# A change to a kernel

A Trainium2 kernel in raw Bass. Each change is traced through the code before it is run; then its result is given, and at the end why.

## The inputs

The reference program's inputs, by name, type and shape:

~~~text
L0_attn_x: float32 [16, 512, 256]
L0_attn_Wr: float32 [256, 256]
L0_attn_Wk: float32 [256, 256]
L0_attn_Wv: float32 [256, 256]
L0_attn_Wo: float32 [256, 256]
L0_attn_W1: float32 [1024, 256]
L0_attn_b1: float32 [1024]
L0_attn_W2: float32 [256, 1024]
L0_attn_b2: float32 [256]
L0_attn_ln1_g: float32 [256]
L0_attn_ln1_b: float32 [256]
L0_attn_ln2_g: float32 [256]
L0_attn_ln2_b: float32 [256]
L0_ffn_We: float32 [8, 256, 256]
L0_ffn_be: float32 [8, 256]
L0_ffn_Wg: float32 [256, 8]
L0_ffn_bg: float32 [8]
~~~

## The kernel

This version passes the check below. Parts that the changes do not touch are left out, as marked.

~~~python
import itertools
from contextlib import ExitStack
import concourse.bass as bass
from concourse import mybir
F32 = mybir.dt.float32
F32R = mybir.dt.float32r
U32 = mybir.dt.uint32
ALU = mybir.AluOpType
ACT = mybir.ActivationFunctionType
P = 128
B, T, D, F, E = 16, 512, 256, 1024, 8
STEPS = 16
N = STEPS * B
CHUNKS = T // STEPS
TILES = N // P
DK = D // P
FK = F // P
# ... lines 18 to 25 left out
COL_H2 = COL_H1 + FK * B
# ... lines 27 to 29 left out
LAG_Y = 1
LAG_S = 3
LAG_Z = 5
LAG_M = 6
LAG_F = 7
LIF_BEATS = CHUNKS + 4
FIRST_STEADY = LAG_F
LAST_FULL = CHUNKS - 1 + LAG_Y
LAST_BEAT = CHUNKS - 1 + LAG_F
FIRST_TAIL = CHUNKS + LAG_S
C_B1, C_B2, C_G1, C_BE1 = 0, FK, FK + DK, FK + 2 * DK
C_BG = C_BE1 + DK
C_IOTA = C_BG + TILES * E
C_ID = C_IOTA + E
C_G2 = C_ID + P
C_BE2 = C_G2 + D
C_BEXP = C_BE2 + TILES * D
C_ALL = C_BEXP + D
PIECE = DK * D
PIECE0 = DK * (D + E)
W1_PIECES = DK * F // PIECE
W2_PIECES = FK * D // PIECE
PIECES = W1_PIECES + W2_PIECES + E
RAW_SLOTS = 6
WARM = 5
BRIDGE = 14
BRIDGE_ATTN, BRIDGE_T, BRIDGE_W1 = 46, 4, 8
BRIDGE_Y = 12
TERM_SLOTS = E - 2
ROW_HH, ROW_LH, ROW_HL = 0, 32, 64
STACK = ROW_HL + E
STEADY = dict(y=(0, 1, 2, 3, 4), y_low=5, z_sum=5, spikes_h1=(), fin_sum=5,
              gate=(6, 7, 8, 9, 10, 11, 12, 13, 14, 15, 17, 19), add_e0=(18, 22),
              ln1_sum=8, ln1_stats=(9, 9), ln1_aggr=10, ln1_norm=12, x1_low=19,
# ... lines 64 to 83 stand in the diff
        self.k = k
    @property
    def edge(self):
        return self.k < FIRST_STEADY or self.k > LAST_FULL
    @property
    def split_y(self):
        return self.k >= FIRST_STEADY and self.has(LAG_RKV)
    @property
    def late(self):
        return self.k > LAST_FULL
    @property
    def ahead(self):
        return self.late and Beat(self.k - 1).late and self.has(LAG_S)
    @property
    def tail(self):
        return self.k >= FIRST_TAIL
    @property
    def last_m(self):
        return self.k == LAST_BEAT - LAG_F + LAG_M
    @property
    def early(self):
        return self.k < FIRST_STEADY
    @property
    def dve_spikes(self):
        return FK if self.edge else 0
    def value(self, per, lag, add=0):
        return per * (self.k - lag) + add
    def has(self, lag):
        return 0 <= self.k - lag < CHUNKS + (lag == LAG_X)
    def lif(self):
        return 0 <= self.k < LIF_BEATS
    def chunk(self, lag):
        return self.value(1, lag)
    def slot(self, lag, slots):
        return (self.k - lag) % slots
    def fills(self, add=0):
        done = lambda lag: min(max(self.k - lag, 0), CHUNKS)
        return 3 * done(LAG_RKV) + 4 * done(LAG_Y) + done(LAG_S) + add
    def w2_fills(self):
        return self.fills(-4 if Beat(self.k - 1).has(LAG_Y) else 0)
    def loads(self, lag, slots):
        return 16 * ((self.k - lag) // slots + 1)
def some(n):
    return n > 0
def build(nc, x_T, x_tok, w_rkv, w_o, w_1, w_2, w_e0, w_e, consts, out):
    with ExitStack() as ctx:
        def sb(name, shape, dt=F32):
            return ctx.enter_context(nc.sbuf_tensor(name, shape, dt))
        def sem(name):
            return ctx.enter_context(nc.semaphore(name))
# ... lines 134 to 138 left out
        w2_hi, w2_lo = sb("w2_hi", [P, FK * D], F32R), sb("w2_lo", [P, FK * D], F32R)
# ... lines 140 to 151 left out
        xa = sb("xa", [P, TILES, D])
# ... lines 153 to 156 left out
        x1n = sb("x1n", [P, TILES, D])
        x1 = sb("x1", [P, 4, DK, N])
        x1_hi, x1_lo = sb("x1_hi", [P, DK, N], F32R), sb("x1_lo", [P, DK, N], F32R)
        s1 = sb("s1", [P, FK, N], F32R)
# ... lines 161 to 166 left out
        odd_sum = sb("odd_sum", [P, 2, TILES, D])
        acc = sb("acc", [P, 2, TILES, D])
        res = sb("res", [P, TILES, D])
# ... lines 170 to 176 left out
        gate = sb("gate", [P, 2, TILES, E])
        gate_parts = sb("gate_parts", [P, TILES, STACK], F32R)
        gate_T = sb("gate_T", [STACK, TILES, P], F32R)
        stats = [sb(f"stats{i}", [P, TILES, 6]) for i in range(4)]
        mv = [sb(f"mv{i}", [P, TILES, 2]) for i in range(4)]
        veps = [sb(f"veps{i}", [P, TILES]) for i in range(4)]
        shift = [sb(f"shift{i}", [P, TILES]) for i in range(4)]
        rstd = [sb(f"rstd{i}", [P, TILES]) for i in range(4)]
        ps_proj = ctx.enter_context(nc.psum_tensor("ps_proj", [P, 2, 2, N], F32))
        ps_attn = ctx.enter_context(nc.psum_tensor("ps_attn", [P, 2, 256], F32))
        ps_zx = ctx.enter_context(nc.psum_tensor("ps_zx", [P, 2, 256], F32))
        ps_e0 = ctx.enter_context(nc.psum_tensor("ps_e0", [P, TILES, 512], F32))
        ps_e = ctx.enter_context(nc.psum_tensor("ps_e", [P, 2, TILES, D], F32))
        consts_loaded = sem("consts_loaded")
        wrkv_loaded = [sem(f"wrkv_loaded{f}") for f in range(3)]
        wrkv_hi_ready, wrkv_lo_ready = sem("wrkv_hi_ready"), sem("wrkv_lo_ready")
        x_hi_ready, x_lo_ready = sem("x_hi_ready"), sem("x_lo_ready")
        xt_lowered = sem("xt_lowered")
        bias_hi_ready, bias_lo_ready = sem("bias_hi_ready"), sem("bias_lo_ready")
        wo_loaded, wo_hi_ready, wo_lo_ready = sem("wo_loaded"), sem("wo_hi_ready"), sem("wo_lo_ready")
        y_hi_ready, y_lo_ready = sem("y_hi_ready"), sem("y_lo_ready")
        raw_loaded = [sem(f"raw_loaded{i}") for i in range(RAW_SLOTS)]
        split_hi, w1_low_ready, low_written = sem("split_hi"), sem("w1_low_ready"), sem("low_written")
        raw_lowered = [sem(f"raw_lowered{i}") for i in range(RAW_SLOTS)]
        xt_loaded = [sem("xt_loaded0"), sem("xt_loaded1")]
        xa_loaded, xb_loaded = sem("xa_loaded"), sem("xb_loaded")
        out_stored = sem("out_stored")
        vec_set, pool_set = sem("vec_set"), sem("pool_set")
        proj_filled, proj_read = sem("proj_filled"), sem("proj_read")
        lif = sem("lif")
        state_steps = sem("state_steps")
        y_steps, attn_done, ln1_steps = sem("y_steps"), sem("attn_done"), sem("ln1_steps")
        x1n_ready, x1T_done, x1_ready = sem("x1n_ready"), sem("x1T_done"), sem("x1_ready")
        x1_hi_ready, x1_lo_ready = sem("x1_hi_ready"), sem("x1_lo_ready")
        s1_ready = sem("s1_ready")
        z_ready, zT_done, xb_ready = sem("z_ready"), sem("zT_done"), sem("xb_ready")
        ln2_steps, ln3_steps = sem("ln2_steps"), sem("ln3_steps")
        x3T_done, x3_hi_ready, x3_lo_ready = sem("x3T_done"), sem("x3_hi_ready"), sem("x3_lo_ready")
        rstd_ready = [sem(f"rstd_ready{i}") for i in range(4)]
        e0_done, expert_done = sem("e0_done"), sem("expert_done")
        gate_steps, gexp_ready = sem("gate_steps"), sem("gexp_ready")
        gateT_done, gateT_ready, bias_done = sem("gateT_done"), sem("gateT_ready"), sem("bias_done")
        e0_added, term_ready = sem("e0_added"), sem("term_ready")
        first_added, last_added, second_added = sem("first_added"), sem("last_added"), sem("second_added")
        even_added, odd_added = sem("even_added"), sem("odd_added")
        fin_steps, x3_ready, res_ready = sem("fin_steps"), sem("x3_ready"), sem("res_ready")
        Y_STEPS, LN1_STEPS, LN2_STEPS, LN3_STEPS, GATE_STEPS, FIN_STEPS = 2, 6, 8, 5, 15, 7
        ADDED = 16 * (E // 2 - 1)
        GATES_DONE = 13
        def experts_of(fill):
            if fill == E - 2:
                return (E - 1,), range(TILES)
# ... lines 229 to 234 left out
                s = slice(p * PIECE, (p + 1) * PIECE)
                return w_1[:, s], w1_hi[:, s], w1_lo[:, s], PIECE
            p -= W1_PIECES
            if p < W2_PIECES:
                s = slice(p * PIECE, (p + 1) * PIECE)
                return w_2[:, s], w2_hi[:, s], w2_lo[:, s], PIECE
            p -= W2_PIECES
            if p == 0:
                return w_e0, we0_hi[:, :], we0_lo[:, :], PIECE0
            return w_e[p - 1], we_hi[:, p - 1, :], we_lo[:, p - 1, :], PIECE
        def pieces_in(k):
            per = {-2: range(0, 4), -1: range(4, 6), 0: range(6, 9), 1: range(9, 12), 2: range(12, 15), 3: range(15, 16)}
            return per.get(k, range(0))
        def negated(p):
            return p >= W1_PIECES
        def lowered_in(k):
            return [p for p in pieces_in(k - 1) if negated(p)]
        def bias_bank(k):
            return ps_attn if Beat(k).late else ps_zx
        def expert_bank(b, fill):
            if not b.tail:
                return ps_e[:, (b.slot(LAG_M, 2) * (E - 1) + fill) % 2]
            i = ((E - 1) * (b.k - FIRST_TAIL) + fill) % 4
# ... lines 258 to 264 stand in the diff
        block = ctx.enter_context(nc.Block())
        @block.sync
        def _(sp):
            def load_xt(b):
                if some(b.value(1, LAG_X + 1)):
                    sp.wait_ge(x_lo_ready, b.value(1, LAG_X + 1))
                s = b.slot(LAG_X, 2)
                sp.dma_start(xt[:, s], x_T[b.chunk(LAG_X)]).then_inc(xt_loaded[s], 16)
            def beat(b):
                if b.has(LAG_X) and b.k != LAG_X + 1:
                    load_xt(b)
                if b.k == LAG_X:
                    for f in range(3):
                        sp.dma_start(wrkv_raw[:, f, :], w_rkv[f]).then_inc(wrkv_loaded[f], 16)
                for p in pieces_in(b.k):
                    src, _, _, n = pieces_of(p)
                    if p >= RAW_SLOTS and not negated(p - RAW_SLOTS):
                        sp.wait_ge(w1_low_ready, p - RAW_SLOTS + 1)
                    if p >= RAW_SLOTS and negated(p - RAW_SLOTS):
                        sp.wait_ge(low_written, p - RAW_SLOTS - W1_PIECES + 1)
                    sp.dma_start(term[:, p % RAW_SLOTS, 0:n], src).then_inc(raw_loaded[p % RAW_SLOTS], 16)
                if b.k == LAG_X:
                    load_xt(Beat(LAG_X + 1))
                    sp.dma_start(cst[:], consts).then_inc(consts_loaded, 16)
                    sp.dma_start(wo[:], w_o).then_inc(wo_loaded, 16)
                if b.has(LAG_Y - 1):
                    if some(b.value(LN1_STEPS, LAG_Y, 1)):
                        sp.wait_ge(ln1_steps, b.value(LN1_STEPS, LAG_Y, 1))
                    sp.dma_start(xa[:], x_tok[b.chunk(LAG_Y - 1)]).then_inc(xa_loaded, 16)
                if b.has(LAG_Z - 1):
                    if some(b.value(LN2_STEPS, LAG_Z, LN2_STEPS)):
# ... lines 296 to 300 left out
        def _(pe):
# ... lines 302 to 309 left out
            def proj_bank(b, fill):
                if some(b.fills(fill - 1)):
# ... lines 312 to 327 left out
            def attn(b):
                pe.wait_ge(y_steps, b.value(Y_STEPS, LAG_Y, Y_STEPS))
                if some(b.value(DK, LAG_Y)):
                    pe.wait_ge(x1_ready, b.value(DK, LAG_Y))
                if some(b.value(1, LAG_M)):
# ... lines 333 to 353 left out
            def x1_T(b):
                pe.wait_ge(x1n_ready, b.value(1, LAG_Y, 1))
                transpose4(ps_attn, lambda k, j: x1n[:, j, k * P:(k + 1) * P], x1T_done)
# ... lines 357 to 359 left out
            def w2(b, fill):
                bank = proj_bank(b, fill)
                pe.wait_ge(s1_ready, b.value(FK, LAG_S, FK))
                for e in range(DK):
                    for ft in range(FK):
                        for part, wp in enumerate((w2_hi, w2_lo)):
                            c = ft * D + e * P
                            mm = pe.matmul(ps_proj[:, bank, e, :], wp[:, c:c + P], s1[:, ft, :],
                                           start=(ft == 0 and part == 0), stop=(ft == FK - 1 and part == 1))
# ... lines 369 to 393 left out
            def expert0(b):
                pe.wait_ge(x3_lo_ready, b.value(1, LAG_M, 1))
                if some(b.value(2, LAG_M)):
# ... lines 397 to 402 left out
            def expert(b, fill):
                if b.tail and (b.k > FIRST_TAIL or fill > 1):
                    if b.k == FIRST_TAIL and fill < 4:
                        pe.wait_ge(proj_read, b.fills())
                    elif b.last_m and fill == E - 2:
# ... lines 408 to 410 left out
                elif some(b.value(E - 1, LAG_M, fill - 1)):
# ... lines 412 to 420 left out
            def gates_T(b):
                pe.wait_ge(gate_steps, b.value(GATE_STEPS, LAG_M, GATE_STEPS))
                if Beat(b.k - 1).late:
                    pe.wait_ge(fin_steps, b.value(FIN_STEPS, LAG_F, 1))
# ... lines 425 to 436 left out
            def z_T(b):
                pe.wait_ge(z_ready, b.value(2, LAG_Z, 2))
                if Beat(b.k - 1).late:
                    pe.wait_ge(x3_lo_ready, b.value(1, LAG_Z))
                elif b.has(LAG_F):
                    pe.wait_ge(fin_steps, b.value(FIN_STEPS, LAG_F, 1))
# ... lines 443 to 450 left out
            def tail(b):
# ... lines 452 to 466 left out
                after = Beat(b.k + 1)
# ... lines 468 to 470 left out
            def beat(b):
                edge = b.edge
                if b.tail:
                    if b.has(LAG_M):
                        tail(b)
                    return
                if b.k == LAG_S + 1:
                    pe.wait_ge(x1_ready, b.value(DK, LAG_Y))
                    bridge(ps_attn[:, 0, :], BRIDGE_Y)
                if b.has(LAG_Z) and edge and b.k < FIRST_STEADY:
                    z_T(b)
                if b.has(LAG_M) and b.k > LAG_M and not Beat(b.k - 1).late:
                    expert0(b)
                if b.has(LAG_Z) and edge and b.k > FIRST_STEADY:
                    z_T(b)
                if b.has(LAG_RKV) and not edge:
# ... lines 487 to 494 left out
                if b.has(LAG_Z) and not edge:
                    z_T(b)
                fill = 0
                if b.has(LAG_RKV):
                    for f in range(3):
                        if f == 2 or edge:
# ... lines 501 to 506 left out
                if b.has(LAG_Y) and b.early:
# ... lines 508 to 510 left out
                if b.has(LAG_S) and b.ahead:
                    for part in (0, 1):
                        expert(b, part)
                if b.has(LAG_S):
                    if b.k == LAG_S:
# ... lines 516 to 518 left out
                if b.has(LAG_M) and not b.early and not b.ahead:
                    expert(b, 0)
                if b.has(LAG_Y) and not b.early:
                    x1_T(b)
                if b.has(LAG_M) and not b.early:
                    for part in ((2,) if b.ahead else (1, 2)):
                        expert(b, part)
                if b.has(LAG_Y):
# ... lines 527 to 529 left out
                    if b.has(LAG_Z) and b.early:
                        x3_T(b)
                    w1(b, fill, (2, 3))
                if b.k == LAG_M - 1:
                    pe.wait_ge(low_written, PIECES - W1_PIECES)
                    expert0(Beat(LAG_M))
                    for part in (0, 1):
                        expert(Beat(LAG_M), part)
                if b.has(LAG_M):
                    for part in ((2, 3) if b.early else (3,)):
                        expert(b, part)
                if b.has(LAG_Z) and not b.early and not b.late:
                    x3_T(b)
                if b.has(LAG_M):
# ... lines 544 to 548 left out
                    after = Beat(b.k + 1)
                    if b.late and not after.tail:
                        expert0(after)
                    biases(b)
                    if b.late and after.tail:
# ... lines 554 to 558 left out
        def _(act):
# ... lines 560 to 576 left out
            def read_x1(b):
                slot = b.slot(LAG_Y, 4)
                if b.has(LAG_M) and not b.early:
                    read_expert(b, 0)
                act.wait_ge(x1T_done, b.value(1, LAG_Y, 1))
                if some(b.value(2, LAG_Y + 4, 2)):
                    act.wait_ge(z_ready, b.value(2, LAG_Y + 4, 2))
                if some(b.fills()):
# ... lines 585 to 590 left out
            def read_expert(b, fill):
                act.wait_ge(expert_done, b.value(E - 1, LAG_M, fill + 1))
                experts, tiles = experts_of(fill)
                bank = expert_bank(b, fill)
                for e in experts:
                    if e == 1:
                        if some(b.value(FIN_STEPS, LAG_M + 1)):
                            act.wait_ge(fin_steps, b.value(FIN_STEPS, LAG_M + 1))
                    elif some(b.value(ADDED, LAG_M + 1, 16 * (e // 2))):
                        act.wait_ge(odd_added if e % 2 else even_added, b.value(ADDED, LAG_M + 1, 16 * (e // 2)))
                if fill == 0:
                    act.wait_ge(gate_steps, b.value(GATE_STEPS, LAG_M, GATES_DONE))
                for e in experts:
                    for j in tiles:
                        dst = odd_sum[:, b.slot(LAG_M, 2), j, :] if e == 1 else term[:, e - 2, j * D:(j + 1) * D]
                        src = bank[:, e - experts[0] if len(experts) == 2 else j, :]
                        last = nc.scalar.activation(dst, src, ACT.Identity,
                                                    scale=gate[:, b.slot(LAG_M, 2), j, e:e + 1])
                last.then_inc(term_ready, 1)
# ... lines 610 to 622 left out
            def read_x3(b):
                act.wait_ge(x3T_done, b.value(1, LAG_Z, 1))
                if some(b.value(E - 1, LAG_Z + 2, E - 1)):
# ... lines 626 to 631 left out
            def high_y(b):
                if some(b.value(1, LAG_Y)):
                    act.wait_ge(attn_done, b.value(1, LAG_Y))
                copy(y_hi[:], y).then_inc(y_hi_ready, 1)
            def weight_low(p):
                _, _, lo, n = pieces_of(p)
                act.wait_ge(raw_lowered[p % RAW_SLOTS], 16 * ((p - W1_PIECES) // RAW_SLOTS + 1))
                negative(lo, term[:, p % RAW_SLOTS, 0:n]).then_inc(low_written, 1)
            def norm_x1(b):
                act.wait_ge(ln1_steps, b.value(LN1_STEPS, LAG_Y, LN1_STEPS))
                normalised(0, x1n, x1n).then_inc(x1n_ready, 1)
            def norm_x3(b):
                act.wait_ge(ln3_steps, b.value(LN3_STEPS, LAG_Z, LN3_STEPS))
                if b.has(LAG_M):
                    act.wait_ge(e0_added, b.value(2, LAG_M, 2))
                if some(b.value(1, LAG_Z)):
                    act.wait_ge(x3T_done, b.value(1, LAG_Z))
                normalised(2, x3, w).then_inc(x3_ready, 1)
            def weigh(b):
                act.wait_ge(gate_steps, b.value(GATE_STEPS, LAG_M, 7))
                nc.scalar.activation(gexp[:], gdiff[:], ACT.Exp).then_inc(gexp_ready, 1)
            def turned_gates(b):
                act.wait_ge(gateT_done, b.value(1, LAG_M, 1))
                if some(b.value(1, LAG_M)):
                    act.wait_ge(bias_done, b.value(1, LAG_M))
                copy(gate_T[:], ps_attn[0:STACK, :, 0:P]).then_inc(gateT_ready, 1)
            def leave(b):
                act.wait_ge(fin_steps, b.value(FIN_STEPS, LAG_F, FIN_STEPS))
                normalised(3, res_of(b), res_of(b)).then_inc(res_ready, 1)
                act.wait_ge(res_ready, b.value(1, LAG_F, 1))
                act.dma_start(out[b.chunk(LAG_F)], res_of(b)[:]).then_inc(out_stored, 16)
            def tail(b):
                if b.has(LAG_M):
# ... lines 665 to 680 stand in the diff
                    leave(b)
            def beat(b):
                if b.tail:
                    tail(b)
                    return
                if b.k == LAG_M:
                    act.wait_ge(low_written, PIECES - W1_PIECES)
                fill = 0
                if b.split_y:
                    act.wait_ge(y_steps, b.value(Y_STEPS, LAG_Y, Y_STEPS))
                    high_y(b)
                if b.has(LAG_RKV):
                    if b.has(LAG_Y):
                        act.wait_ge(y_steps, b.value(Y_STEPS, LAG_Y, Y_STEPS))
                    for f in range(3):
                        to_lif(b, f, 2 * f * B, 2, None)
                        if b.has(LAG_Y) and b.early and f == (0 if b.k == LAG_Y else 1):
                            norm_x1(b)
                        if b.k == LAG_RKV and f < 2:
                            for p in pieces_in(LAG_X)[1 + 2 * f:3 + 2 * f]:
                                weight_high(p)
                    fill += 3
                if b.has(LAG_M):
# ... lines 704 to 708 left out
                if b.has(LAG_Y) and not b.early:
                    norm_x1(b)
                if b.has(LAG_Y) and b.early and b.k > LAG_Y:
# ... lines 712 to 714 left out
                if b.has(LAG_M) and b.early:
                    for part in (0, 1):
                        read_expert(b, part)
                if b.ahead:
                    for part in (0, 1):
                        read_expert(b, part)
                if b.has(LAG_S):
# ... lines 722 to 725 left out
                if b.has(LAG_Z) and b.early:
                    norm_x3(b)
                if b.has(LAG_Y) and not b.early:
                    read_x1(b)
                elif b.has(LAG_M) and not b.early and not b.ahead:
                    read_expert(b, 0)
                if b.has(LAG_M) and not b.early and not b.ahead:
                    read_expert(b, 1)
                if b.has(LAG_Y):
                    if b.has(LAG_S):
                        act.wait_ge(s1_ready, b.value(FK, LAG_S, FK))
# ... lines 737 to 740 left out
                if b.has(LAG_Z) and b.early:
                    read_x3(b)
                if b.has(LAG_M) and not b.early:
                    read_expert(b, 2)
# ... lines 745 to 748 left out
                if b.has(LAG_Z) and not b.early:
# ... lines 750 to 752 left out
                if b.has(LAG_M):
                    for part in ((2, 3) if b.early else (3,)):
                        read_expert(b, part)
# ... lines 756 to 758 left out
                    act.wait_ge(wo_loaded, 16)
                    copy(wo_hi[:], wo[:]).then_inc(wo_hi_ready, 1)
                    act.wait_ge(consts_loaded, 16)
                    negative(bias_stack[:], bias_raw).then_inc(bias_hi_ready, 1)
                if b.has(LAG_Z) and not b.early and not b.late:
                    read_x3(b)
                if b.has(LAG_M):
                    turned_gates(b)
                if b.k == LAG_X:
                    split_x(b)
                    for f in range(3):
                        act.wait_ge(wrkv_loaded[f], 16)
                        negative(wrkv_hi[:, f, :], wrkv_raw[:, f, :]).then_inc(wrkv_hi_ready, 1)
                if not b.has(LAG_Y):
                    for p in pieces_in(b.k)[:1 if b.k == LAG_X else E]:
                        weight_high(p)
                if b.has(LAG_X) and b.k > LAG_X + 1:
                    low_x(b)
                if b.has(LAG_M):
                    for part in (4, 5, 6):
                        read_expert(b, part)
                        if part == 4 and b.has(LAG_Z) and b.late:
                            read_x3(b)
                if b.has(LAG_F):
                    leave(b)
            run_beats(beat)
            act.wait_ge(out_stored, 16 * CHUNKS)
        @block.vector
        def _(dve):
            v = nc.vector
            def spikes_view(slot, tile, tiles):
                return U[:, slot, :, tile * B:(tile + tiles) * B]
            def lif_part(b, c0, c1):
                s = b.k % 2
                done = lif
                before = b.value(2 * STEPS, 0)
                def membrane(t):
                    if some(before + 2 * t):
                        dve.wait_ge(done, before + 2 * t)
                    v.scalar_tensor_tensor(out=U[:, s, t, c0:c1], in0=V[:, c0:c1], scalar=0.5,
                                           in1=U[:, s, t, c0:c1], op0=ALU.mult, op1=ALU.add).then_inc(done, 1)
                def reset(t):
                    dve.wait_ge(done, before + 2 * t + 1)
                    u = U[:, s, t, c0:c1]
                    v.scalar_tensor_tensor(out=V[:, c0:c1], in0=u, scalar=THRESHOLD, in1=u,
                                           op0=ALU.is_lt, op1=ALU.mult).then_inc(done, 1)
                return membrane, reset
            def after(sem_, per, lag, b, n):
                dve.wait_ge(sem_, b.value(per, lag, n))
            def z_sum(b, k):
                if k == 0:
                    if some(b.value(1, LAG_Z)):
                        dve.wait_ge(zT_done, b.value(1, LAG_Z))
# ... lines 812 to 817 left out
            def state_step(b, n):
                batch, part = divmod(n, 2 + BATCH)
                steps = slice(BATCH * batch, BATCH * (batch + 1))
                if some(b.value(STATE_STEPS, 0, n)):
# ... lines 822 to 827 left out
                elif part == 1:
# ... lines 829 to 831 left out
                else:
                    t = BATCH * batch + part - 2
                    if t == 0 and some(b.value(Y_STEPS, LAG_Y, Y_STEPS)):
# ... lines 835 to 838 left out
            def state_in_lif(b, slot):
                if not 0 <= b.k < CHUNKS:
# ... lines 841 to 844 left out
                elif slot >= 7 and batch < STEPS // BATCH - 1 and part < 2 + BATCH:
                    state_step(b, (2 + BATCH) * batch + part)
            def y_stage(b, step):
                if step < STATE_TAIL:
                    state_step(Beat(b.k - LAG_Y), STATE_STEPS - STATE_TAIL + step)
                    return
                after(state_steps, STATE_STEPS, LAG_Y, b, STATE_STEPS)
                if some(b.value(1, LAG_Y)):
# ... lines 853 to 868 left out
            def ln1_sum(b):
                dve.wait_ge(attn_done, b.value(1, LAG_Y, 1))
                dve.wait_ge(xa_loaded, b.value(16, LAG_Y, 16))
                if some(b.value(1, LAG_Y)):
                    dve.wait_ge(x1T_done, b.value(1, LAG_Y))
                v.tensor_tensor(x1n[:], xa[:], ps_attn[:], ALU.add).then_inc(ln1_steps, 1)
            def ln2_scale(b, j):
                if j == 0 and some(b.value(1, LAG_Z)):
# ... lines 877 to 882 left out
            def x1_low(b):
                dve.wait_ge(x1_ready, b.value(DK, LAG_Y, DK))
                dve.wait_ge(x1_hi_ready, b.value(DK, LAG_Y, DK))
                if some(b.fills()):
# ... lines 887 to 889 left out
            def x3_low(b):
                dve.wait_ge(x3_hi_ready, b.value(1, LAG_Z, 1))
                s = b.slot(LAG_Z, 2)
                if some(b.value(E - 1, LAG_Z + 2, E - 1)):
# ... lines 894 to 896 left out
            def gate_stage(b, step):
# ... lines 898 to 911 left out
                if step == 3:
                    chain(5)
                    v.tensor_copy(top_atf[:], top_at[:, :, 0:2]).then_inc(gate_steps, 1)
                    if some(b.value(1, LAG_M)):
# ... lines 916 to 937 left out
                if step == 9:
                    chain(12)
                    if some(b.value(E - 1, LAG_M + 2, E - 1)):
# ... lines 941 to 943 left out
                if step == 10:
                    chain(GATES_DONE)
                    if some(b.value(1, LAG_M)):
# ... lines 947 to 954 left out
            def add_e0(b, j):
                if j == 0:
                    dve.wait_ge(gate_steps, b.value(GATE_STEPS, LAG_M, GATES_DONE))
                    if some(b.value(FIN_STEPS, LAG_M + 1)):
                        dve.wait_ge(fin_steps, b.value(FIN_STEPS, LAG_M + 1))
                v.scalar_tensor_tensor(out=acc[:, b.slot(LAG_M, 2), j, :], in0=ps_e0[:, j, 0:D],
                                       scalar=gate[:, b.slot(LAG_M, 2), j, 0:1], in1=x3[:, j, :],
                                       op0=ALU.mult, op1=ALU.add).then_inc(e0_added, 1)
            def add_expert(b, fill):
# ... lines 964 to 966 left out
                total = acc[:, b.slot(LAG_M, 2)]
# ... lines 968 to 971 left out
                if fill == E - 2:
                    for j in tiles:
                        v.scalar_tensor_tensor(out=res_of(Beat(b.k + 1))[:, j, :], in0=bank[:, j, :],
                                               scalar=gate[:, b.slot(LAG_M, 2), j, experts[0]:experts[0] + 1],
                                               in1=total[:, j, :], op0=ALU.mult, op1=ALU.add).then_inc(fin_steps, 1)
                    return
                j, = tiles
                for n, e in enumerate(experts):
                    if n > 0:
                        dve.wait_ge(first_added, fill - 1)
                    op = v.scalar_tensor_tensor(out=total[:, j, :], in0=bank[:, n, :],
                                                scalar=gate[:, b.slot(LAG_M, 2), j, e:e + 1], in1=total[:, j, :],
                                                op0=ALU.mult, op1=ALU.add)
                    if n == 0:
                        op.then_inc(first_added, 1)
                op.then_inc(last_added, 1)
            def fin_stage(b, step):
                chain = lambda n: after(fin_steps, FIN_STEPS, LAG_F, b, n)
                if step == 0:
                    dve.wait_ge(bias_done, b.value(1, LAG_F, 1))
                    dve.wait_ge(term_ready, b.value(E - 1, LAG_F, E - 1))
                    last_term = term[:, E - 3, 0:PIECE].rearrange("p (j d) -> p j d", j=TILES)
                    v.tensor_tensor(last_term, last_term, bias_bank(b.k - 1)[:], ALU.add).then_inc(fin_steps, 1)
# ... lines 995 to 1003 stand in the diff
                        if b.k == LAST_BEAT or j == 0:
                            chain(2 if b.k < LAST_BEAT else j + 1)
                        bn_stats(3, j, res_of(b)[:, j, :], fin_steps)
                if step == 3:
                    if b.k == LAST_BEAT:
                        dve.wait_ge(res_ready, b.value(1, LAG_F))
                    bn_aggr(b, 3, fin_steps, FIN_STEPS, LAG_F, 4)
                if step == 4:
                    mean_shift(b, 3, fin_steps, LAG_F)
            def split_w1(b, slot):
                if slot >= 0 and slot % 8 == 5 and slot // 8 < len(pieces_in(b.k - 1)):
                    p = pieces_in(b.k - 1)[slot // 8]
                    if not negated(p):
                        _, hi, lo, n = pieces_of(p)
                        dve.wait_ge(split_hi, p + 1)
                        v.tensor_tensor(lo, term[:, p % RAW_SLOTS, 0:n], hi.bitcast(F32),
                                        ALU.subtract).then_inc(w1_low_ready, 1)
            def x_low_second():
                dve.wait_ge(x_hi_ready, 2)
                v.scalar_tensor_tensor(out=x_lo[:], in0=xt[:, 1], scalar=-1.0, in1=x_hi[:].bitcast(F32),
                                       op0=ALU.mult, op1=ALU.subtract).then_inc(x_lo_ready, 1)
            def bias_low():
# ... lines 1026 to 1029 left out
            def next_sum(b):
                dve.wait_ge(lif, b.value(2 * STEPS, 0, 2 * STEPS))
                z_sum(Beat(b.k + 1), 0)
                z_sum(Beat(b.k + 1), 1)
            def tail(b):
# ... lines 1035 to 1039 left out
                if b.k == FIRST_TAIL:
# ... lines 1041 to 1054 left out
                if b.k > FIRST_TAIL:
                    fin_stage(Beat(b.k - 1), 4)
# ... lines 1057 to 1080 left out
                x3_low(b)
                if Beat(b.k + 1).has(LAG_Z):
# ... lines 1083 to 1088 left out
            def last_experts(b):
# ... lines 1090 to 1093 left out
                add_e0(b, 1)
                gate_stage(b, 10)
                gate_stage(b, 11)
                for fill in (2, 3):
                    add_expert(b, fill)
                fin_stage(b, 1)
                fin_stage(b, 2)
                add_expert(b, 4)
                fin_stage(b, 3)
                total = acc[:, b.slot(LAG_M, 2)]
                dve.wait_ge(second_added, 16)
                dve.wait_ge(last_added, 3)
                v.tensor_tensor(total, total, odd_sum[:, b.slot(LAG_M, 2)], ALU.add).then_inc(last_added, 1)
                add_expert(b, 5)
                fin_stage(b, 4)
                dve.wait_ge(bias_done, b.value(1, LAG_M, 1))
                dve.wait_ge(last_added, 5)
                v.tensor_tensor(total, total, bias_bank(b.k)[:], ALU.add).then_inc(last_added, 1)
                add_expert(b, 6)
            def side(b, slot):
                split_w1(b, slot)
                if b.k == 0 and slot == 2:
                    x_low_second()
# ... lines 1117 to 1123 stand in the diff
                        z_sum(b, 1)
                if b.has(LAG_Y):
                    for step in range(5):
                        if slot == at["y"][step]:
                            y_stage(b, step)
                if b.split_y and slot == at["y_low"]:
                    dve.wait_ge(y_hi_ready, b.k - FIRST_STEADY + 1)
                    v.tensor_tensor(y_lo[:], y, y_hi[:].bitcast(F32), ALU.subtract).then_inc(y_lo_ready, 1)
                if b.k == LAG_S and slot == STEPS:
                    dve.wait_ge(wo_hi_ready, 1)
                    v.tensor_tensor(wo_lo[:], wo[:], wo_hi[:].bitcast(F32), ALU.subtract).then_inc(wo_lo_ready, 1)
                if b.has(LAG_S) and b.dve_spikes:
                    for ft in range(FK):
                        if slot == at["spikes_h1"][ft]:
                            spikes_h1(b, ft)
                if b.has(LAG_F) and slot == (at["fin_sum"] if not b.late or Beat(b.k - 1).late else -1):
                    fin_stage(b, 0)
                if b.has(LAG_Z):
                    for j in range(TILES):
                        if slot == at["ln2_stats"][j]:
                            if j == 0:
                                dve.wait_ge(zT_done, b.value(1, LAG_Z, 1))
                            bn_stats(1, j, ps_zx[:, j, :], ln2_steps)
                    if slot == at["ln2_aggr"]:
                        bn_aggr(b, 1, ln2_steps, LN2_STEPS, LAG_Z, 2)
                if b.has(LAG_Y):
                    if slot == at["ln1_sum"]:
                        ln1_sum(b)
                    for j in range(TILES):
                        if slot == at["ln1_stats"][j]:
                            if j == 0:
                                after(ln1_steps, LN1_STEPS, LAG_Y, b, 1)
                            bn_stats(0, j, x1n[:, j, :], ln1_steps)
                    if slot == at["ln1_aggr"]:
                        bn_aggr(b, 0, ln1_steps, LN1_STEPS, LAG_Y, 3)
                    if slot == at["ln1_norm"]:
                        mean_shift(b, 0, ln1_steps, LAG_Y)
                if b.has(LAG_M):
                    for step in range(12):
                        if slot == at["gate"][step]:
                            gate_stage(b, step)
                if b.has(LAG_Y) and slot == X1_LOW.get(b.k, at["x1_low"]):
                    x1_low(b)
                if b.has(LAG_Z):
                    for j in range(TILES):
                        if slot == at["ln2_scale"][j]:
# ... lines 1170 to 1172 left out
                    if slot == at["ln2_add"]:
# ... lines 1174 to 1178 left out
                    if slot == at["ln3_stats"]:
# ... lines 1180 to 1182 left out
                    if slot == at["ln3_aggr"]:
                        bn_aggr(b, 2, ln3_steps, LN3_STEPS, LAG_Z, 2)
                if b.has(LAG_M):
                    for j in range(TILES):
                        if slot == at["add_e0"][j]:
                            add_e0(b, j)
                if b.has(LAG_Z) and slot == at["ln3_shift"]:
                    mean_shift(b, 2, ln3_steps, LAG_Z)
                if b.has(LAG_F):
                    if slot == at["fin_add"]:
                        fin_stage(b, 1)
                    if slot == at["fin_stats"]:
                        fin_stage(b, 2)
                    if slot == at["fin_aggr"]:
                        fin_stage(b, 3)
                if b.has(LAG_Z) and slot == at["x3_low"]:
                    x3_low(b)
                if slot == 2 * STEPS - 1 and Beat(b.k + 1).tail:
                    next_sum(b)
                if b.has(LAG_F) and slot == at["fin_shift"]:
                    fin_stage(b, 4)
            def lif_columns(b):
                has = [0 <= b.k - lag < CHUNKS for lag in (0, 2, 4)]
                edges = [0, COL_H1, COL_H2, COLS]
                return edges[has.index(True)], edges[3 - has[::-1].index(True)]
            def spikes_h1(b, ft):
                if ft == 0 and some(b.w2_fills()):
# ... lines 1210 to 1213 left out
            def beat(b):
                if 0 < b.k <= LIF_BEATS:
                    dve.wait_ge(lif, b.value(2 * STEPS, 0))
                if b.has(LAG_Z) and b.tail:
                    tail(b)
# ... lines 1219 to 1222 left out
                if b.k == LAST_BEAT:
# ... lines 1224 to 1227 left out
                if b.lif():
                    c0, c1 = lif_columns(b)
                    if some(b.fills()):
# ... lines 1231 to 1254 left out
        def _(pool):
# ... lines 1256 to 1261 left out
            def spikes_h1(b, part):
                if part == 0:
                    if some(b.value(2 * STEPS, 0)):
                        pool.wait_ge(lif, b.value(2 * STEPS, 0))
                    if some(b.w2_fills()):
# ... lines 1267 to 1282 left out
            def add_even(b, lag, e):
# ... lines 1284 to 1286 left out
                if some(b.value(ADDED, lag, 16 * (e // 2 - 1))):
                    pool.wait_ge(even_added, b.value(ADDED, lag, 16 * (e // 2 - 1)))
                g.dma_start(acc[:, b.slot(lag, 2)].rearrange("p j d -> p (j d)"), term[:, e - 2, 0:PIECE],
                            accum_op=ALU.add).then_inc(even_added, 16)
            def add_odd(b, lag, e):
                pool.wait_ge(term_ready, b.value(E - 1, lag, term_fills(e)))
                if some(b.value(ADDED, lag, 16 * (e // 2 - 1))):
# ... lines 1294 to 1296 left out
                g.dma_start(odd_sum[:, b.slot(lag, 2)].rearrange("p j d -> p (j d)"), term[:, e - 2, 0:PIECE],
                            accum_op=ALU.add).then_inc(odd_added, 16)
            def add_bias(b):
                pool.wait_ge(xb_loaded, b.value(16, LAG_Z, 16))
                g.dma_start(xb[:], x_tok[b.chunk(LAG_Z)], accum_op=ALU.add).then_inc(xb_ready, 16)
            def beat(b):
                has_y, has_z, has_m, has_f = (b.has(lag) for lag in (LAG_Y, LAG_Z, LAG_M, LAG_F))
                if b.tail:
                    tail(b)
                    return
                if b.has(LAG_S):
                    for part in range((FK - b.dve_spikes) // 2):
                        spikes_h1(b, part)
                if has_z and b.late and not Beat(b.k - 1).late:
                    add_bias(b)
                if has_f:
                    add_even(b, LAG_F, 4)
                    add_odd(b, LAG_F, 5)
                if has_z and not b.late:
                    add_bias(b)
                if has_z and b.early:
# ... lines 1318 to 1322 left out
                if has_f:
                    add_even(b, LAG_F, 6)
                if has_z and not b.early and not b.late:
                    reciprocal_std(b, 1, ln2_steps, LN2_STEPS, LAG_Z, 4)
                if has_f:
                    add_odd(b, LAG_F, 7)
# ... lines 1329 to 1334 left out
                if b.late and Beat(b.k + 1).has(LAG_Z):
                    add_bias(Beat(b.k + 1))
                if has_f:
                    reciprocal_std(b, 3, fin_steps, FIN_STEPS, LAG_F, 6)
                if has_m:
                    add_odd(b, LAG_M, 3)
                if Beat(b.k + 1).tail:
                    add_even(b, LAG_M, 4)
                    add_odd(b, LAG_M, 5)
                for p in lowered_in(b.k + 1):
                    lower_weight(p)
            def tail(b):
                if b.has(LAG_Z):
                    reciprocal_std(b, 1, ln2_steps, LN2_STEPS, LAG_Z, 4)
                if b.k < LAST_BEAT:
                    add_even(b, LAG_F, 6)
                    add_odd(b, LAG_F, 7)
                if b.last_m:
                    pool.wait_ge(term_ready, b.value(E - 1, LAG_M, 2))
                    g.dma_start(odd_sum[:, b.slot(LAG_M, 2)].rearrange("p j d -> p (j d)"), term[:, 0, 0:PIECE],
                                accum_op=ALU.add).then_inc(second_added, 16)
                if b.has(LAG_Z):
                    reciprocal_std(b, 2, ln3_steps, LN3_STEPS, LAG_Z, 4)
                    add_even(b, LAG_M, 2)
                    if Beat(b.k + 1).has(LAG_Z):
                        add_bias(Beat(b.k + 1))
                if b.has(LAG_Z):
                    add_odd(b, LAG_M, 3)
                    add_even(b, LAG_M, 4)
                if b.k == FIRST_TAIL:
                    add_odd(b, LAG_M, 5)
                reciprocal_std(b, 3, fin_steps, FIN_STEPS, LAG_F, 6)
                if b.has(LAG_Z) and b.k > FIRST_TAIL:
                    add_odd(b, LAG_M, 5)
            g.memset(neg_half[:], -0.5).then_inc(pool_set, 1)
            pool.wait_ge(pool_set, 1)
            run_beats(beat)
def kernel(**inputs):
    import numpy as np
    import concourse.bacc as bacc
    from concourse.bass_utils import run_bass_kernel_spmd
    a = {k: np.asarray(v) for k, v in inputs.items()}
    x = a["L0_attn_x"]
    by_time = x.transpose(1, 0, 2).reshape(CHUNKS, N, D)
    col = lambda v, n: v.reshape(n, P).T
    wide = lambda v: np.broadcast_to(v.reshape(1, -1), (P, v.size))
    k_first = lambda m: m.reshape(m.shape[0] // P, P, m.shape[1]).transpose(1, 0, 2)
    we = a["L0_ffn_We"]
    bias_rows = np.zeros((P, D), np.float32)
    for row in (ROW_HH, ROW_LH, ROW_HL):
        bias_rows[row:row + E] = a["L0_ffn_be"]
    consts = np.concatenate([
        col(a["L0_attn_b1"], FK), col(a["L0_attn_b2"], DK), col(a["L0_attn_ln1_g"], DK),
        col(a["L0_attn_ln1_b"], DK), wide(a["L0_ffn_bg"]), wide(a["L0_ffn_bg"]),
        wide(np.arange(E, dtype=np.float32)), np.eye(P, dtype=np.float32),
        wide(a["L0_attn_ln2_g"]), wide(a["L0_attn_ln2_b"]), wide(a["L0_attn_ln2_b"]), bias_rows], axis=1)
    arrays = {
        "x_T": np.concatenate([by_time.transpose(0, 2, 1).reshape(CHUNKS, DK, P, N).transpose(0, 2, 1, 3),
                               np.zeros((1, P, DK, N), np.float32)]),
        "x_tok": by_time.reshape(CHUNKS, TILES, P, D).transpose(0, 2, 1, 3),
# ... lines 1395 to 1397 left out
        "w_2": k_first(a["L0_attn_W2"].T).reshape(P, FK * D),
# ... lines 1399 to 1407 left out
    out = nc.dram_tensor("out", (CHUNKS, P, TILES, D), F32, kind="ExternalOutput").ap()
# ... lines 1409 to 1412 left out
~~~

## The check

Each version is built for the chip and then run in the instruction-level simulator with its race detector on. The run must end, and the outputs must be finite and agree with the reference within bounds. A version can fail by a data race, a semaphore race, a deadlock, NaN or inf, wrong values, a read of memory that it has not written, or a refusal by the build. The simulator fills memory that was never written with NaN and refuses most reads of bytes that still belong to an earlier tile. The race detector takes semaphore waits and drains, with what follows from them, as order. Queue order serves between TensorE's matmuls and transposes, except in the row-tile case below; on another engine it does not order a compute instruction's write after an earlier compute instruction's read, whatever the distance. It also counts as data races, when nothing orders them, two engines on one PSUM bank and 32-partition quadrant, reads included; two matmuls from different row tiles of one tiling mode into one bank and quadrant; and two Pool instructions in which different Q7 cores both read or both write the same 16 partitions, the cores being counted from each operand's start partition. A wait on an engine's compute instruction covers its earlier compute instructions. Most reads of SBUF or PSUM bytes last written under another tensor's name are refused, padding included.

## Change 1, to the kernel above

~~~diff
--- before.py
+++ after.py
@@ -64,20 +64,21 @@
               ln2_stats=(11, 12), ln2_aggr=13, ln2_scale=(16, 17), ln2_add=19,
               ln3_stats=20, ln3_aggr=21, ln3_shift=24, x3_low=30,
               fin_add=24, fin_stats=25, fin_aggr=26, fin_shift=29)
-FILL = dict(z_sum=-1, y=(-1,) * 5, spikes_h1=(0, 1, 2, 3, 3, 5, 6, 8), fin_sum=-1,
+FILL = dict(z_sum=-1, y=(-1,) * 5, spikes_h1=(-1,) * FK, fin_sum=-1,
             gate=(4, 5, 6, 7, 8, 10, 10, 11, 11, 12, 24, 26), add_e0=(13, 14),
-            ln1_sum=4, ln1_stats=(5, 6), ln1_aggr=7, ln1_norm=10, x1_low=17,
+            ln1_sum=1, ln1_stats=(2, 3), ln1_aggr=4, ln1_norm=7, x1_low=17,
             ln2_stats=(0, 0), ln2_aggr=1, ln2_scale=(5, 6), ln2_add=9,
             ln3_stats=10, ln3_aggr=11, ln3_shift=15, x3_low=28,
             fin_add=24, fin_stats=25, fin_aggr=26, fin_shift=31)
+FILL_S = dict(FILL, spikes_h1=(0, 1, 2, 3, 3, 5, 6, 8), ln1_sum=4, ln1_stats=(5, 6), ln1_aggr=7, ln1_norm=10)
 FIRST_Y = dict(FILL, ln1_sum=6, ln1_stats=(7, 8), ln1_aggr=9, ln1_norm=13)
-X1_LOW = {1: 23, 2: 18, 3: 21, 4: 21, 6: 17}
+X1_LOW = {1: 23, 3: 19, 4: 21, 6: 15}
 DRAIN = dict(z_sum=-1, y=(-1,) * 5, spikes_h1=(-1,) * FK, fin_sum=9,
              gate=(-1, -1, -1, -1, 0, 1, 2, 3, 4, 4, 6, 7), add_e0=(11, 12),
              ln1_sum=-1, ln1_stats=(-1, -1), ln1_aggr=-1, ln1_norm=4, x1_low=-1,
              ln2_stats=(0, 1), ln2_aggr=2, ln2_scale=(3, 5), ln2_add=8,
-             ln3_stats=9, ln3_aggr=10, ln3_shift=14, x3_low=23,
-             fin_add=17, fin_stats=18, fin_aggr=19, fin_shift=31)
+             ln3_stats=9, ln3_aggr=10, ln3_shift=16, x3_low=25,
+             fin_add=20, fin_stats=21, fin_aggr=22, fin_shift=31)
 LAST_S = dict(DRAIN, ln3_shift=18, fin_add=22, fin_stats=23, fin_aggr=24, x3_low=26)
 class Beat:
     def __init__(self, k):
@@ -258,7 +259,7 @@
             first = (FIRST_TAIL - LAG_M) * (E - 1) % 2
             return ps_e[:, (first + i) % 2] if i < 2 else ps_proj[:, i - 2]
         def res_of(b):
-            return x1n if b.k == LAST_BEAT else res
+            return x1n if b.k == LAST_BEAT else xa if b.k == FIRST_TAIL else res
         def run_beats(beat):
             for k in range(LAG_X, LAST_BEAT + 1):
                 beat(Beat(k))
@@ -665,16 +666,17 @@
                     weigh(b)
                     for part in (0, 1):
                         read_expert(b, part)
-                if b.k == FIRST_TAIL + 1:
-                    leave(Beat(FIRST_TAIL))
                 if b.has(LAG_Z):
-                    for part in (2, 3, 4):
+                    for part in (2, 3):
                         read_expert(b, part)
                     norm_x3(b)
                 if b.has(LAG_M):
                     turned_gates(b)
                 if b.has(LAG_Z):
+                    read_expert(b, 4)
                     read_x3(b)
+                    if b.k == FIRST_TAIL + 1:
+                        leave(Beat(FIRST_TAIL))
                     for part in (5, 6):
                         read_expert(b, part)
                 if b.k > FIRST_TAIL:
@@ -995,9 +997,10 @@
                 if step == 1:
                     dve.wait_ge(even_added, b.value(ADDED, LAG_F, ADDED))
                     dve.wait_ge(odd_added, b.value(ADDED, LAG_F, ADDED))
-                    if some(b.value(16, LAG_F)):
-                        dve.wait_ge(out_stored, b.value(16, LAG_F))
-                    v.tensor_tensor(res[:], acc[:, b.slot(LAG_F, 2)], odd_sum[:, b.slot(LAG_F, 2)],
+                    stored = b.value(16, LAG_F, -16 if b.k in (FIRST_TAIL, FIRST_TAIL + 1) else 0)
+                    if some(stored):
+                        dve.wait_ge(out_stored, stored)
+                    v.tensor_tensor(res_of(b)[:], acc[:, b.slot(LAG_F, 2)], odd_sum[:, b.slot(LAG_F, 2)],
                                     ALU.add).then_inc(fin_steps, 1)
                 if step == 2:
                     for j in range(TILES):
@@ -1117,7 +1120,7 @@
                 if b.k == LAG_Y + 1 and slot == 2 * STEPS - 1:
                     bias_low()
                 state_in_lif(b, slot)
-                at = STEADY if not b.edge else FIRST_Y if b.k == LAG_Y else FILL if b.early else LAST_S if Beat(b.k + 1).tail else DRAIN
+                at = STEADY if not b.edge else FIRST_Y if b.k == LAG_Y else FILL_S if b.k == LAG_S + 1 else FILL if b.early else LAST_S if Beat(b.k + 1).tail else DRAIN
                 if b.has(LAG_Z):
                     if slot == at["z_sum"]:
                         z_sum(b, 0)
~~~

### Trace

1. Hunks in order.
 - Slot tables: `FILL` moves `spikes_h1` to slot -1 and the ln1 group to slots 1 to 7. `FILL_S` keeps the old slots. `X1_LOW` loses beat 2 and moves beats 3 and 6. `DRAIN` moves `ln3_shift`, `x3_low` and the fin group.
 - `res_of`: beat FIRST_TAIL now uses `xa`.
 - ACT `tail`: `leave(Beat(FIRST_TAIL))` and `read_expert(b, 4)` move later.
 - `fin_stage` step 1: the `out_stored` threshold drops by 16 in two beats, and the target becomes `res_of(b)`.
 - `side`: selects `FILL_S` at beat LAG_S + 1.

2. Numbers. CHUNKS = 32, LAST_FULL = 32, FIRST_TAIL = 35, LAST_BEAT = 38, and `last_m` is beat 37. Early beats are below 7. Beats 35 to 38 finish chunks 28 to 31.

3. `FILL`. `has(LAG_S)` begins at beat 3, so beats 3, 5 and 6 take spikes at -1 and beat 4 uses `FILL_S`. Is slot -1 visited? `z_sum=-1` and `y=(-1,) * 5` already rest on it. Do the spikes read finished state? Beat k begins with `dve.wait_ge(lif, b.value(2 * STEPS, 0))`, so the previous beat's U is complete. The s1 reuse is guarded by `b.w2_fills()`, which names fills of earlier beats and so needs nothing from this beat's DVE. Closed.

4. ln1 at slot 1. `ln1_sum` waits `attn_done`, `xa_loaded` and the previous `x1T_done`. Attention needs `y_steps`, which early beats produce at slot -1, before slot 1. Stats at 2 and 3, aggregate at 4 and shift at 7 keep their chain order. The new wait stands ahead of the gate slots (4 on) and after ln2 stats (0) and aggregate (1). The printed part of `attn` asks for y, earlier x1 and earlier M-stage work, none produced in slots 1 to 4. No cycle shows.

5. `X1_LOW`. Beat 6 runs `x1_low` at 15, the slot of `ln3_shift`; in `side` the `x1_low` test comes first. Could ACT stand at `norm_x3` before reading x1? The early branch for `b.has(LAG_Y) and b.early and b.k > LAG_Y` comes before `norm_x3`, though its body is left out. If that body is `read_x1`, the wait is served; nothing printed contradicts it. `DRAIN` keeps fin_add < fin_stats < fin_aggr < fin_shift, and x3_low (25) after ln3_shift (16).

6. `xa` as result at beat 35. It is `[P, TILES, D]` F32, like `res`. Its last load is at beat 31 (`has(LAG_Y - 1)`), and its last reader `ln1_sum` is at beat 32 on DVE, followed by DVE waits on `ln1_steps`. `fin_stage(35, 1)` writes it under its own name, stats read it, and `leave(Beat(35))` normalises and stores it. `add_expert` with fill 6 at beat 37 targets `res_of(Beat(38))` = x1n, unchanged. Buffer use closes.

7. `read_expert(b, 4)` after `turned_gates`, at beats 35 and 36. The tail bank index is modulo 4, so fill 4's bank is next needed at the following beat's fill 1. `gates_T` asks for `gate_steps` and step 0 of this beat's fin, not for fill 4. No printed cycle.

8. `out_stored` thresholds. Beat 34 waits 16*27 = 432. Beat 35 now also waits 448 - 16 = 432, already met. Beat 36 waits 464 - 16 = 448, meaning stores 0 to 27, the last out of `res`. Beat 37 waits 480. Is data in `res` safe? Store 27 is the last reader of `res` before beat 36, so by bytes the count is right.

9. Can the 448 be met by the wrong increments? Store 28 is issued in `leave(Beat(35))` on ACT and nothing printed makes that wait for store 27. The Trainium skill's DMA page says a wait on a semaphore shared by two DMAs in flight can pass on the later one's partial increments. For that the store must not be ordered after the DVE wait. `leave` now follows `read_x3(36)`, which depends on ln3 of beat 36; whether `fin_stage(36, 1)` lies before that ln3 shift on DVE is in left-out lines. Possible, not settled.

10. What else did the old threshold of 464 order? At beat 36 it proved that store 28 had landed, hence that `normalised(3, ...)` of `leave(Beat(35))` had finished reading `rstd[3]` and `shift[3]`. The LAST_BEAT case, which writes x1n without that wait, carries its own `dve.wait_ge(res_ready, b.value(1, LAG_F))` before `bn_aggr(b, 3, ...)`. No such line is added for beat 35 or 36.

11. Beat 35: does Pool overwrite `rstd[3]` while `leave(Beat(34))` reads it? Pool's tail passes `add_even(b, LAG_M, 2)` and the like, which wait `term_ready` from ACT's beat 35, after `leave(34)` in ACT's queue. A wait on an ACT compute instruction covers its earlier compute instructions, so beat 35 closes.

12. Beat 36: Pool calls `reciprocal_std(b, 3, ...)` after adds of experts 2, 3 and 4. Those wait for term fills holding experts up to 4. ACT reads fills 2, 3 and 4 before `leave(Beat(35))`; only fills 5 and 6 follow it. `add_odd(b, LAG_M, 5)` comes after the reciprocal when b.k > FIRST_TAIL. So Pool's waits do not cover the activation in `leave(Beat(35))`.

13. Could DVE supply the order? The reciprocal waits `fin_steps` through `fin_stage(36, 3)`. Its printed waits are `even_added`, `odd_added`, `out_stored` 448 and the fin chain. Even `x3_low`'s `x3_hi_ready` comes from `read_x3`, the instruction just before `leave`. `fin_stage(35, 4)` supplies the leave but does not wait for it. No printed line has Pool's write to `rstd[3]` wait for ACT's read in `leave(Beat(35))`. The body of `reciprocal_std` is left out, but the explicit LAST_BEAT guard suggests that it holds no such wait.

14. `shift[3]` for beat 36 is written in `fin_stage(Beat(36), 4)` during beat 36.

15. Weighing. The printed lines leave the Pool write of `rstd[3]` at beat 36 unordered with the ACT read in the delayed leave, whatever the left-out DVE order. The semaphore ambiguity at 448 depends on unseen placement and ranks second. A data race is the forecast; a guard in unseen lines could still save it.

Verdict before the run: it fails with a data race (chance of passing: 27 in 100).

### Result

The version failed with a data race.

~~~text
RaceCondition: Single-core race (core 0)
WRITE(rstd3) without proper synchronization with prior op READ(rstd3) which is Activation instruction #1402, but this WRITE is only synchronized with Activation instructions through #1395.
Prior Instruction I-10933 : ACT Activation wait:S[fin_steps]>=203 out=[dt.float32@xa_set:[[512, 128], [1, 256]]] in=[dt.float32@xa_set:[[512, 128], [1, 256]], dt.float32@shift3_set:[[2, 128], [1, 1]], dt.float32@rstd3_set:[[2, 128], [1, 1]], 0] func=ActivationFunctionType.Identity 
Current Instruction I-19915 :  PL TensorTensor wait:S[rstd_ready3]>=59 out=[dt.float32@rstd3_set:[[2, 128], [1, 2]]] in=[dt.float32@veps3_set:[[2, 128], [1, 2]], dt.float32@neg_half_set:[[2, 128], [1, 2]]] op=AluOpType.pow  update:S[rstd_ready3]++1
~~~

## Trying a fix

Steps 10 to 13 found it: `fin_steps` 203 is `leave(Beat(35))`; `rstd_ready3` 59 fits beat 36's reciprocal. Pool can wait for `res_ready` 29 itself; a DVE wait before `ln3_shift` could deadlock. Step 9's ambiguity, from the same lowered threshold, is closed before store 28.

~~~diff
--- before.py
+++ after.py
@@ -661,4 +661,6 @@
                 normalised(3, res_of(b), res_of(b)).then_inc(res_ready, 1)
                 act.wait_ge(res_ready, b.value(1, LAG_F, 1))
+                if b.k == FIRST_TAIL:
+                    act.wait_ge(out_stored, b.value(16, LAG_F))
                 act.dma_start(out[b.chunk(LAG_F)], res_of(b)[:]).then_inc(out_stored, 16)
             def tail(b):
@@ -1367,4 +1369,6 @@
                 if b.k == FIRST_TAIL:
                     add_odd(b, LAG_M, 5)
+                if b.k == FIRST_TAIL + 1:
+                    pool.wait_ge(res_ready, b.value(1, LAG_F))
                 reciprocal_std(b, 3, fin_steps, FIN_STEPS, LAG_F, 6)
                 if b.has(LAG_Z) and b.k > FIRST_TAIL:
~~~

`res_ready` 29 comes from the last activation of `leave(Beat(35))`, so Pool's write follows both reads of `rstd[3]`. Pool's next work in beat 36 is expert 5's add, which that leave does not appear to need, so no cycle shows. ACT's wait for 448 counts only the 28 earlier stores and orders store 28's increments after them. Left-out tail lines could still hide a cycle or another race; passing is likelier. Chance of passing: 80 in 100.

The patched version passed the check.

The run confirms that the patch cures the race; it was not made on a chip. The Pool wait is the direct cure: beat 36's reciprocal now waits for `leave(Beat(35))`, and `add_odd(b, LAG_M, 5)` stands behind it in Pool's queue. ACT's `out_stored` wait answers a doubt that rests on left-out order; no run tested it alone. `fin_stage` step 3's `LAST_BEAT` guard is another place, if left-out order allows.

## Why change 1 failed

The deciding rule, from the check above, is that a write must be ordered after an earlier read on another engine. Before the change, the store wait in `fin_stage` step 1 gave that order indirectly, through DVE to Pool. The old place of `leave(Beat(FIRST_TAIL))`, ahead of parts 2 and 3 in ACT's queue, gave it too, if the `term_ready` waits of Pool's adds of experts 3 and 4 count a fill of those parts (`term_fills` is left out). Change 1 lowered the wait and moved the leave behind those parts.

A chip would be exposed too: the Trainium skill's architecture page says engines run in parallel and synchronise only through semaphores, so late scales could be overwritten (not run).

The trace in hindsight. The forecast was right, and by the real cause. Steps 10, 12 and 13 decided it, and their conclusions hold. Step 13's list of waits leaves out those of `fin_stage` step 0, `bias_done` and `term_ready`; at beat 36 these count beat 35's work, so they do not cover the delayed leave.

Step 13 rested on the left-out body of `reciprocal_std`, and step 12 on the unseen `term_fills`; "only synchronized with Activation instructions through #1395" settles both. Steps 3, 4, 5 and 7 leaned partly on left-out bodies; the patched version keeps the schedule of change 1 and passes.

Step 9's doubt about 448 is not settled for the failing version. The patched version removes it: store 28 is issued after ACT has itself waited for 448, so its increments are ordered after those that the DVE wait counts.

To carry over. When a wait is loosened or a read is moved down its queue, list every other buffer that the old wait or the old place protected, such as the per-row scale the moved instruction reads, and find the wait that still orders its next writer.
